# A change to a kernel

A Trainium2 kernel in raw Bass. Each change is traced through the code before it is run; then its result is given, and at the end why.

## The inputs

From the reference program:

~~~python
kernel_name = 'mk_decoder_postln_d2_seqx_r4_a55b09'
~~~

The reference program's inputs, by name, type and shape:

~~~text
x: float32 [4, 1024, 256]
ctx_1024: float32 [4, 77, 256]
L0_attn_rel_pos: float32 [1]
L0_attn_Wq: float32 [256, 256]
L0_attn_Wk: float32 [256, 256]
L0_attn_Wv: float32 [256, 256]
L0_attn_Wo: float32 [256, 256]
L0_xattn_W_out: float32 [256, 256]
L0_xattn_b_out: float32 [256]
L0_ffn_router_w: float32 [256, 64]
L0_ffn_router_b: float32 [64]
L0_ffn_w1: float32 [64, 256, 64]
L0_ffn_b1: float32 [64, 64]
L0_ffn_w2: float32 [64, 64, 256]
L0_ffn_b2: float32 [64, 256]
L0_ffn_sw1: float32 [2, 256, 512]
L0_ffn_sb1: float32 [2, 512]
L0_ffn_sw2: float32 [2, 512, 256]
L0_ffn_sb2: float32 [2, 256]
L1_attn_w_q: float32 [64, 256]
L1_attn_w_k: float32 [64, 256]
L1_attn_w_v: float32 [64, 256]
L1_attn_w_o: float32 [256, 64]
L1_attn_gate: float32 [1]
L1_attn_memory: float32 [64, 64]
L1_attn_memory_norm: float32 [64]
L1_xattn_W_q: float32 [256, 256]
L1_xattn_W_k: float32 [256, 256]
L1_xattn_W_v: float32 [256, 256]
L1_xattn_W_o: float32 [256, 256]
L1_xattn_b_o: float32 [256]
L1_ffn_router_w: float32 [8, 256]
L1_ffn_w_gate: float32 [8, 512, 256]
L1_ffn_w_up: float32 [8, 512, 256]
L1_ffn_w_down: float32 [8, 256, 512]
~~~

## The kernel

This version passes the check below. Parts that the changes do not touch are left out, as marked.

~~~python
from contextlib import ExitStack
import numpy as np
import concourse.bass as bass
from concourse import mybir
F32 = mybir.dt.float32
ALU = mybir.AluOpType
ACT = mybir.ActivationFunctionType
AX = mybir.AxisListType
P = 128
NB, SEQ, DM = 4, 1024, 256
NT = NB * SEQ
KC = DM // P
# ... lines 13 to 18 left out
STEPS = SEQ // P
# ... lines 20 to 22 left out
E1, H1, K1 = 8, 512, 2
# ... lines 24 to 28 left out
UNITS = ES * HS // P
# ... lines 30 to 37 left out
        self.place, turn = {}, {r: 0 for r in rings}
        for job, ring in jobs:
# ... lines 40 to 43 left out
def take(nc, sems, name):
    sems.append(nc.alloc_semaphore(name))
# ... lines 46 to 56 left out
class SharedExperts:
    def __init__(self, nc, ctx, sems):
        def sb(name, shape):
            return ctx.enter_context(nc.sbuf_tensor(f"shared_{name}", shape, F32))
# ... lines 61 to 108 left out
class Rest:
    def __init__(self, nc, ctx, link):
        self.nc, self.link, self.begun = nc, link, False
        self.ones = ctx.enter_context(nc.sbuf_tensor("rest_ones", [P, 2, NB], F32))
    def __call__(self, pool):
        step = Step(pool, self.link)
        if not self.begun:
            self.begun = True
# ... lines 117 to 123 stand in the diff
        for stage, ahead, part in sequence:
            if 0 <= n - ahead < STEPS:
                order.append((stage, n - ahead, part))
    return order
def with_units(order):
    behind = {("wout", STEPS - 1, 1): 2, ("x2t", STEPS - 1, 1): 1, ("rt", STEPS - 1, 0): 2, ("rank", STEPS - 1, 0): 1,
              ("b2", STEPS - 1, 1): 2}
    out, unit = [], 0
    for job in order:
        out.append(job)
        for _ in range(behind.get(job, 0)):
            out.append(("unit", unit, 0))
            unit += 1
    assert unit == UNITS
    return out
def with_late(order):
    behind = [("x0t", 0, 1), ("sig", 0, 0)]
    for i in range(4):
        behind += [("x1t", i, 1), ("q", i, 1), ("mx", i, 1), ("mx", i, 3)]
    behind = behind[:STEPS * K0 + 1 - LATE - 3]
    out, n = [], STEPS * K0 + 1 - len(behind)
    for job in order:
        out.append(job)
        if job in behind:
# ... lines 148 to 153 stand in the diff
    ("wo", 1, 0), ("wo", 1, 1), ("put", 3, 0), ("v", 0, 0), ("v", 0, 1), ("ln1", 1, 0),
    ("wout", 2, 0), ("wout", 2, 1), ("cwt", 3, 0), ("put", 3, 1), ("qk", 0, 0), ("x1t", 1, 0), ("x1t", 1, 1),
    ("mx", 1, 0), ("ln2", 2, 0), ("qk", 0, 1), ("b2", 3, 0), ("b2", 3, 1), ("mx", 1, 1), ("res", 1, 0), ("put", 3, 2),
    ("qk", 0, 2), ("x2t", 2, 0), ("x2t", 2, 1), ("mx", 1, 2), ("put", 3, 3), ("qk", 0, 3), ("mx", 1, 3), ("put", 3, 4),
    ("kt", 0, 0), ("ret", 0, 0), ("kt", 0, 1), ("put", 3, 5), ("mt", 1, 0), ("rt", 2, 0), ("put", 3, 6), ("put", 3, 7),
    ("sc", 1, 0), ("mix", 0, 0), ("top", 2, 0), ("ret", 0, 1), ("pv", 1, 0), ("sc", 1, 1), ("mix", 0, 1), ("up", 0, 0),
    ("rank", 2, 0), ("sc", 1, 2), ("pv", 1, 1), ("sc", 1, 3), ("pv", 1, 2), ("pv", 1, 3),
]
SEQUENCE1 = [
    ("kvt", 1, 0), ("mt", 3, 0), ("wo", 2, 0), ("wo", 2, 1), ("sc", 3, 0), ("ln2", 4, 0), ("num", 1, 0), ("num", 1, 1),
    ("rank", 5, 0), ("sc", 3, 1), ("x2t", 4, 0), ("ln1", 2, 0), ("x2t", 4, 1), ("pv", 3, 0), ("sc", 3, 2), ("pv", 3, 1),
    ("put", 5, 0), ("x1t", 2, 0), ("x1t", 2, 1), ("rt", 4, 0), ("top", 4, 0), ("sc", 3, 3), ("pv", 3, 2), ("q", 2, 0),
    ("pv", 3, 3), ("q", 2, 1), ("x0t", 0, 0), ("x0t", 0, 1), ("mx", 2, 0), ("wout", 3, 0), ("mx", 2, 1), ("lqk", 0, 0),
    ("up", 1, 0), ("sig", 0, 0), ("mx", 2, 2), ("lv", 0, 0), ("ct", 1, 0), ("tri", 0, 0), ("tri", 0, 1), ("mx", 2, 3),
    ("wout", 3, 1),
]
def attention_phase(nc, sems, shared, layer, d, src, src_t, dst, dst_t, experts, prefetch, lists, slots, weights, page_ends,
# ... lines 171 to 177 stand in the diff
    E = experts
    R, K = (R0, K0) if first else (R1, K1)
    TS = NB * P
    with ExitStack() as ctx:
        def sb(name, shape, dt=F32):
            return ctx.enter_context(nc.sbuf_tensor(f"{name}_{layer}", shape, dt))
# ... lines 184 to 186 left out
        psum = {k: ctx.enter_context(nc.psum_tensor(f"bank{k}_{layer}", [P, 512], F32)) for k in range(4)}
        psum["w"] = wide
# ... lines 189 to 196 left out
        wout = sb("wout", [P, KC, DM])
        bout = sb("bout", [P, DM])
        router = sb("router", [P, KC, E])
        half = sb("half", [P, NB])
        eps = sb("eps", [P, NB])
        minus = sb("minus", [P, NB])
# ... lines 203 to 208 left out
        mv = sb("mv", [P, 2, NB, 2])
        rs = sb("rs", [P, 2, 4, NB])
# ... lines 211 to 219 left out
        x2t = sb("x2t", [P, KC, TS])
        lg = sb("lg", [P, NB, E])
        ex = sb("ex", [P, NB, E])
        top8 = sb("top8", [P, NB, 8])
        tsum = sb("tsum", [P, 2, NB])
        nmax = sb("nmax", [P, NB])
        before = sb("before", [P, P])
# ... lines 227 to 232 left out
        late = sb("late", [P, NB, E])
# ... lines 234 to 237 left out
        place = sb("place", [P, NB, E])
        slot = sb("slot", [P, NB, K])
        if first:
# ... lines 241 to 261 left out
            rest = sb("rest", [P, NB, E])
# ... lines 263 to 266 left out
        else:
# ... lines 268 to 280 left out
            sig = sb("sig", [P, 2, 2, P])
# ... lines 282 to 302 left out
        mv_done = [sem("mv1_done"), sem("mv2_done")]
        rstd = [sem("rstd1"), sem("rstd2")]
# ... lines 305 to 320 left out
        else:
            gate_exp = sem("gate_exp")
            sig_done = sem("sig_done")
            comb_done = sem("comb_done")
        def filled(eng, job):
# ... lines 326 to 331 stand in the diff
        def empties(ins, job):
            ins.then_inc(free[plan.place[job][0]], 1)
        def col(t):
            return t.rearrange("(c p) n -> p c n", p=P)
        def blanks(i):
# ... lines 337 to 343 left out
        others = [(causal[:], d["causal"]), (wout[:], col(d["wout"])), (bout[:], d["bout"]), (router[:], col(d["router"])),
                  (before[:], d["before"]), (ones_sq[:], d["ones_sq"])]
        context = (ctx_t, d["ctx_t"].rearrange("b (c p) n -> p b c n", p=P))
        if first:
# ... lines 348 to 352 left out
            loads += [(wo[:], col(d["wo"])),
                      (router_b[:], d["router_b"].broadcast_to([P, E])), (b2[:], d["b2"]),
# ... lines 355 to 373 left out
        def _(sp):
# ... lines 375 to 399 left out
            for n in range(STEPS + 3 if first else 0):
                for k, at in clearing(n):
                    sp.dma_start(lists[at * CLEAR * R0:(at + 1) * CLEAR * R0, :].rearrange("(p t) n -> p t n", p=P),
                                 zero[:].unsqueeze(1).broadcast_to([P, CLEAR * R0 // P, DM])).then_inc(blank[k], 16)
# ... lines 404 to 414 left out
                if 0 <= n - 2 < STEPS:
                    emptied(sp, ("x2t", n - 2, 0))
                    emptied(sp, ("x2t", n - 2, 1))
                    for b in range(NB):
                        at = b * SEQ + (n - 2) * P
                        sp.dma_start(dst_t[:, at:at + P].rearrange("(c p) n -> p c n", p=P),
                                     x2t[:, :, b * P:(b + 1) * P]).then_inc(sent_cols, 16)
# ... lines 422 to 436 left out
                if 0 <= n - 2 < STEPS:
# ... lines 438 to 440 left out
                    sp.dma_start(route[n - 2, 0], place[:].rearrange("p b e -> p (b e)")).then_inc(sent_place, 16)
# ... lines 442 to 457 left out
            if first:
                sp.wait_ge(sent_cols, 64 * STEPS)
                sp.wait_ge(sent_place, 16 * STEPS)
                sp.wait_ge(sent_cw, 16 * STEPS)
# ... lines 462 to 475 stand in the diff
            begin_here(pool)
            nc.gpsimd.memset(half[:], -0.5)
            nc.gpsimd.memset(minus[:], -1.0)
            nc.gpsimd.memset(eps[:], LN_EPS).then_inc(pool_ready, 1)
# ... lines 480 to 484 left out
            if first:
                for n in range(ES):
                    nc.gpsimd.tensor_tensor(b2[:], b2[:], sb2[0:E, n], ALU.add).then_inc(pool_ready, 1)
                    pool.wait_ge(pool_ready, POOL_READY - 1 + n)
            for stage, i, part_no in order:
                if stage == "late":
                    late_on_pool(pool, i)
                if stage == "ln1":
                    norm_scale(0, i)
                if stage == "ln1" and not first:
                    pool.wait_ge(x1_done, NB * (i + 1))
                    if i >= ahead:
                        emptied(pool, ("wout", i - ahead, 1))
# ... lines 498 to 504 stand in the diff
                        pool.wait_ge(blank[i], 16 * len(blanks(i)))
                    elif part_no > 2 or i >= STEPS - 2:
                        shared.rest(pool)
                    b, at = part_no // 2, 4 * (part_no % 2)
                    for k in range(at, at + 4):
                        pool.indirect_dma_start(
                            out=lists, out_offset=bass.IndirectOffsetOnAxis(ap=slots[:, b, i, k:k + 1], axis=0),
                            in_=z2[i % 3][:, b, :], in_offset=None).then_inc(scattered[i % 3], 16)
# ... lines 513 to 519 stand in the diff
                                out=lists, out_offset=bass.IndirectOffsetOnAxis(ap=slots[:, b, i, k:k + 1], axis=0),
                                in_=x2[:, i % 2, b, :], in_offset=None).then_inc(scattered[i % 2], 16)
            if first:
                pool.wait_ge(blank[STEPS - 1], 16 * len(blanks(STEPS - 1)))
        @block.scalar
        def _(act):
# ... lines 526 to 533 left out
            for job in order:
                stage, i, p = job
                pair = slice(2 * p, 2 * p + 2)
                if stage == "unit":
# ... lines 538 to 544 left out
                if stage in ("x0t", "x1t", "x2t"):
                    out = {"x0t": xt, "x1t": x1t, "x2t": x2t}[stage]
                    ps = filled(act, job)
                    if stage == "x2t" and first and i:
# ... lines 549 to 565 left out
                if stage == "q":
                    move(qt[:, p], filled(act, job)[:], job)
                if stage == "mt":
                    move(peak_t[:], filled(act, job)[:], job)
                if stage == "sc":
# ... lines 571 to 577 stand in the diff
                    ps = filled(act, job)
                    move(cwt[:], ps[0:E], job)
                if stage == "ln1":
                    act.wait_ge(rstd[0], i + 1)
                    for b in range(NB):
# ... lines 583 to 593 stand in the diff
        @block.vector
        def _(dve):
            step = Step(dve, shared.dve_step)
            made = [0]
            def make(ins):
# ... lines 599 to 601 left out
            def norm_sums(which, job, z, residual):
                stage, i, p = job
                if first or stage == "wout":
                    of = slice(2 * p, 2 * p + 2)
                    numbers = (2 * p, 2 * p + 1)
                else:
                    of = slice(p, NB, 2)
                    numbers = (p, p + 2)
                ps = filled(dve, job)
                empties(nc.vector.tensor_tensor(z[:, of], ps[:].rearrange("p (b n) -> p b n", b=2), residual[:, of],
                                                ALU.add), job)
                emptied(dve, job)
                nc.vector.bn_stats(stats[:, which, numbers[0]], z[:, numbers[0]])
                step(nc.vector.bn_stats(stats[:, which, numbers[1]], z[:, numbers[1]]))
                nc.vector.bn_aggr(mv[:, which, numbers[0]], stats[:, which, numbers[0]])
                nc.vector.bn_aggr(mv[:, which, numbers[1]], stats[:, which, numbers[1]]).then_inc(mv_done[which], 1)
# ... lines 618 to 672 left out
            for job in order:
# ... lines 674 to 678 left out
                if stage == "res":
                    dve.wait_ge(x1_done, NB * (i + 1))
                    nc.vector.tensor_tensor(x1b[:, i % ahead], x[:, i % 2], bout[:].unsqueeze(1).broadcast_to([P, NB, DM]),
                                            ALU.add).then_inc(x1b_done, 1)
# ... lines 683 to 758 left out
                if stage == "pv":
# ... lines 760 to 765 left out
                    for h in range(2):
                        ins = nc.vector.tensor_tensor(
                            ratio[:].rearrange("p (c t h e) -> p h c t e", c=KC, t=4, h=2)[:, h],
                            turned[:].rearrange("p (c h t e) -> p h c t e", c=KC, h=2, t=4)[:, h, :, :, 0:XD],
                            rden[:].rearrange("p (c h t) -> p h c t", c=KC, h=2)[:, h].unsqueeze(3)
                            .broadcast_to([P, KC, 4, XD]), ALU.mult)
# ... lines 772 to 774 left out
                if stage == "rt":
                    ps = filled(dve, job)
                    logits = ps[:, 0:NB * E].rearrange("p (b e) -> p b e", b=NB)
                    if first:
                        empties(nc.vector.tensor_tensor(lg[:], logits, router_b[:].unsqueeze(1)
                                                        .broadcast_to([P, NB, E]), ALU.add), job)
# ... lines 781 to 783 left out
                    step(nc.vector.tensor_reduce(nmax[:], lg[:], AX.X, ALU.max))
                    nc.vector.tensor_tensor(lg[:], lg[:], nmax[:].unsqueeze(2).broadcast_to([P, NB, E]),
                                            ALU.subtract).then_inc(lg_done, 1)
                if stage == "top":
                    dve.wait_ge(ex_done, i + 1)
# ... lines 789 to 797 stand in the diff
                    step(nc.vector.tensor_scalar(chosen[:], rest[:], 0.0, None, ALU.is_lt))
                    step(nc.vector.tensor_tensor(rest[:], chosen[:], ex[:], ALU.mult))
                    if i:
                        dve.wait_ge(sent_cw, 16 * i)
                    nc.vector.tensor_tensor(cw[:], rest[:], tsum[:, 1].unsqueeze(2).broadcast_to([P, NB, E]),
                                            ALU.mult).then_inc(cw_done, 1)
                    for b in range(NB):
                        ins = nc.vector.tensor_tensor(counts[:, b + 1], counts[:, b], chosen[:, b], ALU.add)
# ... lines 806 to 808 left out
                if stage == "top" and not first:
                    for b in range(NB):
                        ins = nc.vector.max_index(top_u[:, b], top8[:, b], ex[:, b])
                    step(ins)
                    step(nc.vector.tensor_copy(top_i[:].rearrange("p (b k) -> p b k", b=NB), top_u[:, :, 0:K1]))
# ... lines 814 to 827 stand in the diff
                    ends = page_ends[:, i]
                    step(nc.vector.tensor_scalar(pages_i[:, 0], ps[:, NB * E:(NB + 2) * E]
                                                 .rearrange("p (a e) -> p a e", a=2), float(R - 1), None, ALU.add))
                    step(nc.vector.tensor_scalar(pages_i[:, 1], pages_i[:, 0], R.bit_length() - 1, None,
                                                 ALU.logical_shift_right))
                    step(nc.vector.tensor_copy(pages[:], pages_i[:, 1]))
                    nc.vector.tensor_scalar(book[:, 3], pages[:, 0], float(R), None, ALU.mult)
                    step(nc.vector.tensor_tensor(book[:, 0], pages[:, 1], pages[:, 0], ALU.subtract))
                    step(nc.vector.tensor_tensor_scan(ends, ones_row[:], book[:, 0],
                                                      page_ends[:, i - 1, E - 1:E] if i else 0.0, ALU.mult, ALU.add))
                    step(nc.vector.tensor_tensor(book[:, 1], ends, book[:, 0], ALU.subtract))
                    step(nc.vector.tensor_tensor(book[:, 1], book[:, 1], pages[:, 0], ALU.subtract))
                    step(nc.vector.scalar_tensor_tensor(out=book[:, 2], in0=book[:, 1], scalar=float(R),
                                                        in1=base[:], op0=ALU.mult, op1=ALU.subtract))
                    if first and i:
                        dve.wait_ge(sent_place, 16 * i)
                    nc.vector.tensor_tensor(place[:], ranks, base[:].unsqueeze(1).broadcast_to([P, NB, E]), ALU.add)
                    empties(nc.vector.tensor_tensor(late[:], ranks, book[:, 3].unsqueeze(1)
                                                    .broadcast_to([P, NB, E]), ALU.is_ge), job)
                    emptied(dve, job)
                    step(nc.vector.scalar_tensor_tensor(out=book[:, 1], in0=book[:, 0], scalar=0.0,
                                                        in1=book[:, 2], op0=ALU.is_gt, op1=ALU.mult))
                    step(nc.vector.tensor_tensor(base[:], base[:], book[:, 1], ALU.add))
# ... lines 851 to 858 left out
                    else:
                        step(nc.vector.tensor_tensor(placed[:], hot[:],
                                                     place[:].unsqueeze(2).broadcast_to([P, NB, K1, E]), ALU.mult))
                        step(nc.vector.tensor_reduce(slot[:], placed[:], AX.X, ALU.add))
# ... lines 863 to 866 left out
                if stage == "b2":
# ... lines 868 to 870 left out
                    pair = slice(2 * p, 2 * p + 2)
                    empties(nc.vector.tensor_tensor(x2s[:, pair], ps[:].rearrange("p (b n) -> p b n", b=2),
                                                    z2[i % 3][:, pair], ALU.add), job)
        @block.tensor
        def _(pe):
            mm, tr = nc.tensor.matmul, nc.tensor.transpose
            def take_bank(job):
                k, use = plan.place[job]
                if use:
                    pe.wait_ge(free[k], use)
                return psum[k]
            def fills(ins, job):
                ins.then_inc(full[plan.place[job][0]], 1)
            def quarter(r):
# ... lines 885 to 890 stand in the diff
            else:
                pe.wait_ge(consts, CONSTS)
                for b in range(NB):
                    out = take_bank(("key", b, 0))
                    for g in range(KC):
                        for c in range(KC):
                            mm(out[:, g * CTX:(g + 1) * CTX], wk[:, c, g * P:(g + 1) * P], ctx_t[:, b, c],
                               start=c == 0, stop=c == KC - 1)
                    for c in range(KC):
                        ins = mm(out[0:CTX, DM:2 * DM], ctx_t[:, b, c], wv[:, c], start=c == 0, stop=c == KC - 1)
                    fills(ins, ("key", b, 0))
# ... lines 902 to 905 left out
            for job in order:
# ... lines 907 to 909 left out
                if first and job == ("mx", 0, 0):
                    pe.wait_ge(ready, READY)
                if stage == "unit":
                    if i == 0:
                        emptied(pe, ("sc", STEPS - 1, NB - 1))
# ... lines 915 to 920 stand in the diff
                    if p:
                        continue
                    outs = [take_bank((stage, i, h)) for h in range(2)]
                else:
                    out = take_bank(job)
                if stage == "qk":
                    pe.wait_ge(xt_in[i % 2], 64 * (i // 2 + 1))
                    for c in range(KC):
                        ins = mm(out[:], wqk[:, c, p * P:(p + 1) * P], xt[:, i % 2, c], start=c == 0, stop=c == KC - 1)
                    fills(ins, job)
                if stage == "v":
                    pe.wait_ge(xt_in[i % 2], 64 * (i // 2 + 1))
                    for bb in range(2):
                        for c in range(KC):
                            ins = mm(out[:, bb * DM:(bb + 1) * DM], xt[:, i % 2, c, toks(2 * p + bb)], wv[:, c],
                                     start=c == 0, stop=c == KC - 1)
                    fills(ins, job)
                if stage == "kt":
                    for a in range(2, 4):
                        emptied(pe, ("qk", i, a))
                    for bb in range(2):
                        for c in range(KC):
                            ins = tr(out[:, (bb * KC + c) * P:(bb * KC + c + 1) * P], qk[:, 2 + c, toks(2 * p + bb)],
# ... lines 944 to 955 left out
                if stage == "mix":
# ... lines 957 to 959 left out
                    for bb in range(2):
                        b = 2 * p + bb
                        for g in range(2):
# ... lines 963 to 966 left out
                            for r in range(4):
                                h = 4 * g + r
                                of = (r * 4 + bb * 2 + g) * P
# ... lines 970 to 991 left out
                if stage in ("x0t", "x1t", "x2t"):
# ... lines 993 to 996 left out
                    for bb in range(2):
                        b = 2 * p + bb
                        of = x[:, i % 2, b] if stage != "x2t" else z2[i % 3][:, b] if first else x2[:, i % 2, b]
# ... lines 1000 to 1089 left out
                if stage == "sc":
                    emptied(pe, ("mt", i, 0))
                    for n in range(4):
                        c, h = n // 2, n % 2
                        for r in range(4):
                            mm(out[0:CTX, r, n * P:(n + 1) * P], keys[quarter(r), p, c, h * CTX:(h + 1) * CTX],
                               qt[quarter(r), c, toks(p)], start=True, stop=False, skip_group_check=True)
                        for r in range(4):
                            ins = mm(out[0:CTX, r, n * P:(n + 1) * P], sel[quarter(r), n], peak_t[quarter(r), toks(p)],
                                     start=False, stop=True, skip_group_check=True)
                    fills(ins, job)
                if stage == "pv":
                    emptied(pe, ("sc", i, p))
                    for c in range(KC):
                        for h in range(2):
                            at = (c * 2 + h) * P
                            for r in range(4):
                                of = (r * 4 + c * 2 + h) * P
                                ins = mm(out[quarter(r), at:at + P], vals[:, p, c * 8 + 2 * r + h],
                                         pt[0:CTX, p % 2, of:of + P], start=True, stop=True)
                    fills(ins, job)
                if stage == "wout":
                    pe.wait_ge(att_done, NB * i + 2 * p + 2)
                    for bb in range(2):
                        for c in range(KC):
                            ins = mm(out[:, bb * DM:(bb + 1) * DM], att_t[:, c, toks(2 * p + bb)], wout[:, c],
                                     start=c == 0, stop=c == KC - 1)
# ... lines 1117 to 1128 stand in the diff
                    ins = mm(out[:, 0:NB * E], ones_sq[:], counts[:, 0:NB].rearrange("p b e -> p (b e)"), start=False,
                             stop=True)
                    ins = mm(out[:, NB * E:(NB + 2) * E].rearrange("p (a e) -> p a e", a=2), ones_sq[:],
                             counts[:, 0::NB], start=True, stop=True)
                    fills(ins, job)
                if stage == "cwt":
                    pe.wait_ge(cw_done, i + 1)
                    for b in range(NB):
                        ins = tr(out[0:E, toks(b)], cw[:, b], ident[:])
                    fills(ins, job)
                if stage == "b2":
                    emptied(pe, ("cwt", i, 0))
                    for bb in range(2):
                        ins = mm(out[:, bb * DM:(bb + 1) * DM], cwt[:, toks(2 * p + bb)], b2[:], start=True, stop=True)
                    fills(ins, job)
# ... lines 1144 to 1149 left out
        return ([(sent_rows[k], 16 * len(range(k, STEPS, 2))) for k in range(2)] + [(slot_done, STEPS)],
                [(scattered[k], 16 * NB * K1 * len(range(k, STEPS, 2))) for k in range(2)])
# ... lines 1152 to 1156 left out
def feed_order():
    begun = -(-PAGES_OF_STEP[0] // 4)
    order, unit, eighth, weigh, to_send = [], [UNITS], [0], [0], []
# ... lines 1160 to 1176 left out
    def weights(n):
# ... lines 1178 to 1202 left out
def feed_phase(nc, sems, shared_sems, d, w1, w_in, lists, page_ends, results, slots, weights, last_x2, last_slots, src, src_t, dst,
# ... lines 1204 to 1207 left out
    order = feed_order()
    with ExitStack() as ctx:
        def sb(name, shape, dt=F32):
            return ctx.enter_context(nc.sbuf_tensor(f"e_{name}", shape, dt))
        def sem(name):
            return take(nc, sems, f"e_{name}")
        def bank(name):
            return ctx.enter_context(nc.psum_tensor(f"e_{name}", [P, 512], F32))
# ... lines 1216 to 1240 left out
        half, eps, stats, mv = sums_memory
        consts2 = sem("consts2")
        w2_in = sem("w2_in")
        put = sem("put")
        plan = sem("plan")
# ... lines 1246 to 1259 left out
        stats_done, mv_done, ve_done, rstd = sem("stats_done"), sem("mv_done"), sem("ve_done"), sem("rstd")
# ... lines 1261 to 1275 left out
        def scale(pool, s):
            pool.wait_ge(mv_done, s + 1)
            nc.gpsimd.tensor_tensor(mv[:, s % 2, :, 2], mv[:, s % 2, :, 1], eps[:], ALU.add).then_inc(ve_done, 1)
            pool.wait_ge(ve_done, s + 1)
            nc.gpsimd.tensor_tensor(mv[:, s % 2, :, 3], mv[:, s % 2, :, 2], half[:], ALU.pow).then_inc(rstd, 1)
# ... lines 1281 to 1288 left out
        def gather(pool, c):
# ... lines 1290 to 1299 left out
            if c:
                shared_sems.rest(pool)
# ... lines 1302 to 1308 left out
        def add_up(dve, n):
# ... lines 1310 to 1322 left out
            if k == K0 - 1:
                dve.wait_ge(summed, n + 1)
                if s:
                    dve.wait_ge(mv_done, s)
# ... lines 1327 to 1334 left out
                ins.then_inc(mv_done, 1)
        def norm(dve, n):
            dve.wait_ge(rstd, n + 1)
# ... lines 1338 to 1356 left out
        def _(sp):
# ... lines 1358 to 1381 left out
            shared = 2
            for kind, n in order:
                if kind == "quad":
                    if n == 0:
                        for of_before, count in put_before:
                            sp.wait_ge(of_before, count)
                        sp.wait_ge(put, 16 * NB * K0)
# ... lines 1389 to 1413 left out
        def _(pool):
            of_last, count = placed
            pool.wait_ge(of_last, count)
            for b in range(NB):
                for k in range(K0):
                    if k % 4 == 0:
                        shared_sems.rest(pool)
                    pool.indirect_dma_start(
                        out=lists, out_offset=bass.IndirectOffsetOnAxis(ap=last_slots[:, b, k:k + 1], axis=0),
                        in_=last_x2[:, b, :], in_offset=None).then_inc(put, 16)
            begin_here(pool)
            nc.gpsimd.memset(half[:], -0.5)
            nc.gpsimd.memset(eps[:], LN_EPS).then_inc(ready, 1)
# ... lines 1427 to 1462 left out
        def _(dve):
            step = [0]
            def work(ins):
                step[0] += 1
                ins.then_inc(plan, 1)
                dve.wait_ge(plan, step[0])
# ... lines 1469 to 1496 left out
            def begin():
# ... lines 1498 to 1501 left out
                nc.vector.tensor_copy(w2[:].rearrange("p (g q) n -> p q g n", q=2)[:, :, :, DM], b1[:]).then_inc(plan, 1)
                dve.wait_ge(plan, PLANNED + 1)
                dve.wait_ge(w_in, 16)
                stage(0)
            for kind, n in order:
# ... lines 1507 to 1511 left out
                if kind == "weigh":
                    s, part = n // 6, n % 3
                    pair = slice(n % 6 // 3 * 2, n % 6 // 3 * 2 + 2)
                    place, cw = (routed[:, a].rearrange("p (b e) -> p b e", b=NB)[:, pair] for a in range(2))
                    if n:
                        dve.wait_ge(weighed, n)
                    else:
                        dve.wait_ge(put, 16 * NB * K0)
# ... lines 1520 to 1543 left out
        def _(pe):
            mm, tr = nc.tensor.matmul, nc.tensor.transpose
# ... lines 1546 to 1576 left out
            for kind, n in order:
                if kind == "unit":
# ... lines 1579 to 1583 left out
                    if n == PLAN_BEHIND:
                        begin_here(pe)
                        pe.wait_ge(consts2, 16 * len(loads2))
                        pe.wait_ge(plan, PLANNED - 1)
# ... lines 1588 to 1590 left out
                if kind == "quad":
                    if n == 0:
                        pe.wait_ge(plan, PLANNED)
# ... lines 1594 to 1605 left out
def gated_order():
    at = {}
    def put(T, item):
# ... lines 1609 to 1624 left out
    order = []
# ... lines 1626 to 1628 left out
def gated_phase(nc, sems, shared, d, wg, wu, w_in, lists, page_ends, results, slots, weights, src, dst, block, over,
# ... lines 1630 to 1634 left out
    order = gated_order()
    with ExitStack() as ctx:
        def sb(name, shape, dt=F32):
            return ctx.enter_context(nc.sbuf_tensor(f"d_{name}", shape, dt))
        def sem(name):
            return take(nc, sems, f"d_{name}")
        def bank(name):
            return ctx.enter_context(nc.psum_tensor(f"d_{name}", [P, 512], F32))
# ... lines 1643 to 1660 left out
        mv = sb("mv", [P, 4, 4])
        half = sb("half", [P, 1])
        eps = sb("eps", [P, 1])
        wd = sb("wd", [P, E1 * HC, DM])
        consts, wd_in = sem("consts"), sem("wd_in")
        plan = sem("plan")
# ... lines 1667 to 1675 left out
        summed, mv_done, ve_done, rstd = sem("summed"), sem("mv_done"), sem("ve_done"), sem("rstd")
# ... lines 1677 to 1728 left out
        def _(pool):
            begin_here(pool)
            nc.gpsimd.memset(half[:], -0.5)
            nc.gpsimd.memset(eps[:], LN_EPS).then_inc(shared.ready, 1)
            pool.wait_ge(shared.ready, 2)
# ... lines 1734 to 1744 left out
            def scale(u):
                pool.wait_ge(mv_done, u + 1)
                nc.gpsimd.tensor_tensor(mv[:, u % 4, 2:3], mv[:, u % 4, 1:2], eps[:], ALU.add).then_inc(ve_done, 1)
                pool.wait_ge(ve_done, u + 1)
                nc.gpsimd.tensor_tensor(mv[:, u % 4, 3:4], mv[:, u % 4, 2:3], half[:], ALU.pow).then_inc(rstd, 1)
# ... lines 1750 to 1772 left out
        def _(dve):
            step = [0]
            links = Step(dve, shared.dve_step)
            def work(ins):
                step[0] += 1
                ins.then_inc(plan, 1)
                dve.wait_ge(plan, step[0])
# ... lines 1780 to 1787 left out
            dve.wait_ge(shared.turned, 2)
# ... lines 1789 to 1803 left out
            for kind, n in order:
                if kind == "tile":
# ... lines 1806 to 1811 left out
                    nc.vector.tensor_tensor(h[:, n % 2], gate[:, n % 2], up[n % 2][:], ALU.mult).then_inc(h_done, 1)
# ... lines 1813 to 1816 left out
                if kind == "sum":
# ... lines 1818 to 1821 left out
                    dve.wait_ge(got[n % NG], 16 * K1 * (n // NG + 1))
# ... lines 1823 to 1825 left out
                    nc.vector.scalar_tensor_tensor(out=sum_of, in0=picked[:, n % NG, 1], scalar=weights[:, b, s, 1:2],
                                                   in1=sum_of, op0=ALU.mult, op1=ALU.add).then_inc(summed, 1)
# ... lines 1828 to 1831 left out
                    nc.vector.bn_aggr(mv[:, n % 4, 0:2], stats[:, n % 2]).then_inc(mv_done, 1)
                if kind == "norm":
                    s, b = n // NB, n % NB
                    dve.wait_ge(rstd, n + 1)
                    nc.vector.tensor_scalar(acc[:, s % NA, b], acc[:, s % NA, b], mv[:, n % 4, 0:1], mv[:, n % 4, 3:4],
                                            ALU.subtract, ALU.mult).then_inc(out_done, 1)
        @block.tensor
        def _(pe):
            mm, tr = nc.tensor.matmul, nc.tensor.transpose
# ... lines 1841 to 1874 left out
            pe.wait_ge(plan, PLANNED - 1)
            tr(hp[0:1, 0:P], of_page[:], ident[:]).then_inc(shared.turned, 1)
            rows_in(0)
            pe.wait_ge(plan, PLANNED)
# ... lines 1879 to 1885 left out
def decoder(nc, a, out):
# ... lines 1887 to 1895 left out
    layer0.update(wq=a["L0_wq"], wk=a["L0_wk"], wv=a["L0_wv"], wo=a["L0_wo"], wout=a["L0_wout"], bout=a["L0_bout"],
                  router=a["L0_router"], router_b=a["L0_router_b"], b2=a["L0_b2"], sb2=a["L0_sb2"],
                  sw1=a["L0_sw1"], sw2=a["L0_sw2"], sb1=a["L0_sb1"])
    layer1 = {k: a[k] for k in ("ident", "head_mask", "ctx_t", "causal", "iota", "before", "ones_sq")}
    layer1.update(wq1=a["L1_mq"], wk1=a["L1_mk"], wv1=a["L1_mv"], wo1=a["L1_mo"], gate=a["L1_gate"],
                  memory=a["L1_memory"], mem_norm=a["L1_norm"], mem_norm_rows=a["L1_norm_rows"],
                  wq=a["L1_wq"], wk=a["L1_wk"], wv=a["L1_wv"], wout=a["L1_wout"], bout=a["L1_bout"],
                  router=a["L1_router"])
    with ExitStack() as ctx:
# ... lines 1905 to 1919 left out
        sums_memory = [ctx.enter_context(nc.sbuf_tensor(f"sums_{name}", shape, F32)) for name, shape in (
            ("half", [P, NB]), ("eps", [P, NB]), ("stats", [P, NB, 6]), ("mv", [P, 2, NB, 4]))]
        shared = Shared(nc, sems)
        shared.rest = Rest(nc, ctx, shared.pool_step)
        experts = SharedExperts(nc, ctx, sems)
        with nc.Block() as block:
            over, put_before, placed = attention_phase(
                nc, sems, shared, 0, layer0, a["x"], a["x_t"], res1, res1_t, E0, load_layer0, lists0, slots0, weights0, page_ends0,
                halves[1], route0, block, units=experts)
            last_x2 = halves[1][:, 6144:7168].rearrange("p (b n) -> p b n", b=NB)
            over, kept, late_on_pool, late_on_vector = feed_phase(
                nc, sems, shared, dict(w2=a["L0_w2"], b1=a["L0_b1"], ident=a["ident"], tile_no=a["dest"]), as_cols[0], w_in, lists0, page_ends0, results0,
                       slots0, weights0, last_x2, slots0[:, :, STEPS - 1], res1, res1_t, mid, halves[1], route0,
                       block, over, put_before, placed, sums_memory, experts)
            over, put_before = attention_phase(
                nc, sems, shared, 1, layer1, mid.rearrange("(b s) n -> b s n", b=NB), None, res2, None, E1, load_layer1,
                        lists0, slots1, weights1, page_ends1, block=block, over=over, kept=kept,
                            late_on_pool=late_on_pool, late_on_vector=late_on_vector, units=experts)
            gated_phase(nc, sems, shared, dict(wd=a["L1_wd"], ident=a["ident"], tile_no=a["dest"]), as_cols[0], as_cols[1], w_in,
# ... lines 1939 to 1999 left out
~~~

## The check

Each version is built for the chip and then run in the instruction-level simulator with its race detector on. The run must end, and the outputs must be finite and agree with the reference within bounds. A version can fail by a data race, a semaphore race, a deadlock, NaN or inf, wrong values, a read of memory that it has not written, or a refusal by the build. The simulator fills memory that was never written with NaN and refuses most reads of bytes that still belong to an earlier tile.

## Change 1, to the kernel above

~~~diff
--- before.py
+++ after.py
@@ -117,7 +117,7 @@
             step(self.nc.gpsimd.memset(self.ones[:], 1.0))
         step(self.nc.gpsimd.tensor_tensor(self.ones[:, 1], self.ones[:, 0], self.ones[:, 0], ALU.pow))
 WIDE = ("ret", "mx", "sc")
-MARKS = ("ln1", "ln2", "res", "top", "put", "sig", "late", "unit")
+MARKS = ("ln1", "ln2", "res", "top", "put", "sig", "late", "unit", "rt2")
 def steady(sequence):
     order = []
     for n in range(STEPS + max(ahead for _, ahead, _ in sequence)):
@@ -148,6 +148,14 @@
             out.append(("late", n, 0))
             n += 1
     return out
+def with_end(order):
+    n = STEPS - 1
+    start = order.index(("rt", n - 1, 0))
+    end = [("rt", n - 1, 0), ("sc", n, 3), ("wout", n, 0), ("top", n - 1, 0), ("pv", n, 2), ("pv", n, 3), ("ln2", n, 0),
+           ("wout", n, 1), ("x2t", n, 0), ("rank", n - 1, 0), ("ln2", n, 1), ("rt", n, 0), ("x2t", n, 1), ("rt2", n, 0),
+           ("put", n - 1, 0), ("top", n, 0), ("rank", n, 0), ("put", n, 0)]
+    assert sorted(order[start:] + [("ln2", n, 1), ("rt2", n, 0)]) == sorted(end), order[start:]
+    return order[:start] + end
 def bank_jobs(order):
     return [(job, "wide" if job[0] in WIDE else "narrow") for job in order if job[0] not in MARKS]
 SEQUENCE0 = [
@@ -171,7 +179,7 @@
                     spare=None, route=None, block=None,
                     over=(), kept=(), late_on_pool=None, late_on_vector=None, units=None):
     first = layer == 0
-    order = with_units(steady(SEQUENCE0)) if first else with_late(steady(SEQUENCE1))
+    order = with_units(steady(SEQUENCE0)) if first else with_end(with_late(steady(SEQUENCE1)))
     prep_jobs = [] if first else [(("key", b, 0), "narrow") for b in range(NB)]
     plan = Banks(prep_jobs + bank_jobs(order), {"wide": ["w"], "narrow": [0, 1, 2, 3]}, shared.uses)
     score_scale = 1.0 if first else float(XD) ** -0.5
@@ -326,6 +334,8 @@
             k, use = plan.place[job]
             eng.wait_ge(full[k], use + 1)
             return psum[k]
+        def halved(i):
+            return not first and i == STEPS - 1
         def emptied(eng, job):
             k, use = plan.place[job]
             eng.wait_ge(free[k], use + 1)
@@ -462,14 +472,14 @@
         @block.gpsimd
         def _(pool):
             step = Step(pool, shared.pool_step)
-            def norm_scale(which, i):
-                var, mean = mv[:, which, :, 1], mv[:, which, :, 0]
-                pool.wait_ge(mv_done[which], 2 * (i + 1))
-                step(nc.gpsimd.tensor_tensor(rs[:, which, 0], var, eps[:], ALU.add))
-                nc.gpsimd.tensor_tensor(rs[:, which, 2], mean, minus[:], ALU.mult)
-                step(nc.gpsimd.tensor_tensor(rs[:, which, 1], rs[:, which, 0], half[:], ALU.pow))
-                nc.gpsimd.tensor_tensor(rs[:, which, 3], rs[:, which, 2], rs[:, which, 1], ALU.mult)\
-                    .then_inc(rstd[which], 1)
+            def norm_scale(which, i, of=slice(0, NB), pairs=2):
+                var, mean = mv[:, which, of, 1], mv[:, which, of, 0]
+                ve, rstds, less, shift = (rs[:, which, k, of] for k in range(4))
+                pool.wait_ge(mv_done[which], 2 * i + pairs)
+                step(nc.gpsimd.tensor_tensor(ve, var, eps[:, of], ALU.add))
+                nc.gpsimd.tensor_tensor(less, mean, minus[:, of], ALU.mult)
+                step(nc.gpsimd.tensor_tensor(rstds, ve, half[:, of], ALU.pow))
+                nc.gpsimd.tensor_tensor(shift, less, rstds, ALU.mult).then_inc(rstd[which], 1)
             if not first:
                 for n in range(LATE, LATE + 3):
                     late_on_pool(pool, n)
@@ -498,7 +508,10 @@
                     nc.gpsimd.tensor_tensor(x1b[:, i % ahead], x[:, i % 2], bout[:].unsqueeze(1).broadcast_to([P, NB, DM]), ALU.add)\
                         .then_inc(x1b_done, 1)
                 if stage == "ln2":
-                    norm_scale(1, i)
+                    if halved(i):
+                        norm_scale(1, i, slice(2 * part_no, 2 * part_no + 2), part_no + 1)
+                    else:
+                        norm_scale(1, i)
                 if stage == "put" and first and i < STEPS - 1:
                     if part_no == 0:
                         pool.wait_ge(slot_done, i + 1)
@@ -513,7 +526,9 @@
                 if stage == "put" and not first:
                     pool.wait_ge(slot_done, i + 1)
                     for b in range(NB):
-                        if b == 2:
+                        if b == 2 and halved(i):
+                            shared.rest(pool)
+                        elif b == 2:
                             pool.wait_ge(scattered[i % 2], 16 * (NB * K1 * (i // 2) + b * K1))
                         for k in range(K1):
                             pool.indirect_dma_start(
@@ -571,7 +586,7 @@
                     ps = filled(act, job)
                     empties(nc.scalar.activation(pt[0:CTX, p % 2].rearrange("k (j n) -> k j n", j=4), ps[0:CTX],
                                                  ACT.Exp, scale=score_scale), job)
-                if stage == "rt":
+                if stage == ("rt2" if halved(i) else "rt"):
                     act.wait_ge(lg_done, i + 1)
                     nc.scalar.activation(ex[:], lg[:], ACT.Exp).then_inc(ex_done, 1)
                 if stage == "cwt":
@@ -583,11 +598,11 @@
                         nc.scalar.activation(x[:, i % 2, b], x[:, i % 2, b], ACT.Identity, bias=rs[:, 0, 3, b:b + 1],
                                              scale=rs[:, 0, 1, b:b + 1]).then_inc(x1_done, 1)
                 if stage == "ln2":
-                    act.wait_ge(rstd[1], i + 1)
+                    act.wait_ge(rstd[1], i + 1 + p)
                     if not first and i >= 2:
                         act.wait_ge(scattered[i % 2], 16 * NB * K1 * (i // 2))
                         act.wait_ge(sent_rows[i % 2], 16 * (i // 2))
-                    for b in range(NB):
+                    for b in range(2 * p, 2 * p + 2) if halved(i) else range(NB):
                         nc.scalar.activation(z2[i % 3][:, b] if first else x2[:, i % 2, b], z2[i % len(z2)][:, b], ACT.Identity,
                                              bias=rs[:, 1, 3, b:b + 1], scale=rs[:, 1, 1, b:b + 1])\
                             .then_inc(x2_done, 1)
@@ -789,9 +804,9 @@
                     for b in range(NB):
                         ins = nc.vector.max(top8[:, b], ex[:, b])
                     step(ins)
-                    step(nc.vector.tensor_reduce(tsum[:, 0], top8[:, :, 0:8 if first else K1], AX.X, ALU.add))
+                if stage == "top" and first:
+                    step(nc.vector.tensor_reduce(tsum[:, 0], top8[:, :, 0:8], AX.X, ALU.add))
                     step(nc.vector.reciprocal(tsum[:, 1], tsum[:, 0]))
-                if stage == "top" and first:
                     for b in range(NB):
                         ins = nc.vector.match_replace(rest[:, b], top8[:, b], ex[:, b], -1.0)
                     step(ins)
@@ -814,14 +829,16 @@
                     step(nc.vector.tensor_tensor(hot[:].rearrange("p b k e -> p (b k) e"),
                                                  iota[:].unsqueeze(1).broadcast_to([P, NB * K1, E]),
                                                  top_i[:].unsqueeze(2).broadcast_to([P, NB * K1, E]), ALU.is_equal))
-                    nc.vector.tensor_tensor(weights[:, :, i, :], top8[:, :, 0:K1],
-                                            tsum[:, 1].unsqueeze(2).broadcast_to([P, NB, K1]), ALU.mult)
                     step(nc.vector.tensor_tensor(chosen[:], hot[:, :, 0], hot[:, :, 1], ALU.add))
                     for b in range(NB):
                         ins = nc.vector.tensor_tensor(counts[:, b + 1], counts[:, b], chosen[:, b], ALU.add)
                         if b < NB - 1:
                             step(ins)
                     ins.then_inc(mask_done, 1)
+                    step(nc.vector.tensor_reduce(tsum[:, 0], top8[:, :, 0:K1], AX.X, ALU.add))
+                    step(nc.vector.reciprocal(tsum[:, 1], tsum[:, 0]))
+                    nc.vector.tensor_tensor(weights[:, :, i, :], top8[:, :, 0:K1],
+                                            tsum[:, 1].unsqueeze(2).broadcast_to([P, NB, K1]), ALU.mult)
                 if stage == "rank":
                     ps = filled(dve, job)
                     ranks = ps[:, 0:NB * E].rearrange("p (b e) -> p b e", b=NB)
@@ -885,6 +902,13 @@
                 return slice(32 * r, 32 * (r + 1))
             def toks(b):
                 return slice(b * P, (b + 1) * P)
+            def route_rows(out, i, rows, last):
+                for b in rows:
+                    for c in range(KC):
+                        ins = mm(out[:, b * E:(b + 1) * E], x2t[:, c, toks(b)], router[:, c], start=c == 0,
+                                 stop=c == KC - 1)
+                if last:
+                    fills(ins, ("rt", i, 0))
             begin_here(pe)
             if first:
                 pe.wait_ge(consts_soon, 16 * len(soon))
@@ -915,6 +939,9 @@
                     units.inward(nc, pe, i, wide[:, 0])
                     if i:
                         units.outward(nc, pe, i - 1, [wide[:, 1], wide[:, 2]])
+                if stage == "rt2":
+                    emptied(pe, ("x2t", i, 1))
+                    route_rows(psum[plan.place[("rt", i, 0)][0]], i, range(2, NB), True)
                 if stage in MARKS:
                     continue
                 if stage in ("tri", "num") or (stage == "wo" and not first):
@@ -1117,12 +1144,9 @@
                     fills(ins, job)
                 if stage == "rt":
                     emptied(pe, ("x2t", i, 0))
-                    emptied(pe, ("x2t", i, 1))
-                    for b in range(NB):
-                        for c in range(KC):
-                            ins = mm(out[:, b * E:(b + 1) * E], x2t[:, c, toks(b)], router[:, c], start=c == 0,
-                                     stop=c == KC - 1)
-                    fills(ins, job)
+                    if not halved(i):
+                        emptied(pe, ("x2t", i, 1))
+                    route_rows(out, i, range(2 if halved(i) else NB), not halved(i))
                 if stage == "rank":
                     pe.wait_ge(mask_done, i + 1)
                     mm(out[:, 0:NB * E], before[:], chosen[:].rearrange("p b e -> p (b e)"), start=True, stop=False)
~~~

### Trace

1. The hunks in order.
- `MARKS` gains "rt2", a job with no PSUM bank.
- `with_end` replaces the layer 1 tail from ("rt", 6, 0) on.
- `order` uses it for layer 1 only.
- `halved(i)` is true for layer 1, i = 7.
- `norm_scale` takes a batch slice and a pair count (`mv`, `rs`, `eps`, `minus`, `half`, `mv_done`, `rstd`).
- Pool `ln2` runs in two halves at i = 7.
- Pool `put` at i = 7 replaces a `scattered` wait with `shared.rest`.
- ACT moves the Exp to "rt2" at i = 7; `ln2` waits `i + 1 + p` and covers a pair.
- DVE `top`: layer 1 moves the `tsum` reduce, the reciprocal and `weights` behind `mask_done`.
- PE: `route_rows`, the "rt2" branch, and `rt` in two parts.

2. Does the assertion in `with_end` hold? In `steady(SEQUENCE1)`, trip 10 from rt on gives rt6, top6, sc7.3, pv7.2, pv7.3, wout7.0, wout7.1. Trip 11 gives ln2 7, rank6, x2t7.0, x2t7.1, put6, rt7, top7. Trip 12 gives rank7, put7. That is 16 jobs. The late jobs hang on x0t 0, sig 0, x1t and q of i below 4, and mx of i below 3, all earlier. The new list has 18 entries: the same 16 plus ("ln2", 7, 1) and ("rt2", 7, 0). The sorted lists agree.

3. wout7.0 now stands before pv7.2. Can PE wait for ever? It waits `att_done` at 28 + 0 + 2 = 30. pv7.0 and pv7.1 precede rt6 in every queue. The increment of `att_done` is in left-out lines, but sc and pv carry p as the batch (`toks(p)`, `keys[..., p, ...]`), and a threshold of `2 * p + 2` fits one increment per pv. After pv7.1 the count is 30. The product reads `toks(0)` and `toks(1)` of `att_t`; pv7.2 concerns other columns.

4. `pt`: sc7.3 writes half 1, last read by pv7.1. PE issues sc7.3 after pv7.1, and matmuls complete in program order, so `full` for sc7.3 covers the read. pv7.2 reads half 0. Unchanged in effect.

5. Banks. Reading the narrow ring as round robin, rt6 a, wout7.0 b, pv7.2 c, pv7.3 d, wout7.1 a, x2t7.0 b, rank6 c, rt7 d, x2t7.1 a, rank7 b. Each reuse waits on a job that its consumer reaches earlier. rt7 keeps d over x2t7.1, which uses a. `Banks` itself is left out, but only ("rt", 7, 0) stays open, and only one narrow job is taken while it does.

6. Cross-engine order. DVE: rt6, wout7.0, top6, pv7.2, pv7.3, wout7.1, rank6, rt7, top7, rank7. ACT: Exp6, sc7.3, ln2 7.0, x2t7.0, ln2 7.1, x2t7.1, rt2. Pool: ln2 7.0, ln2 7.1, put6, put7. PE: rt6, sc7.3, wout7.0, pv7.2, pv7.3, wout7.1, x2t7.0, rank6, rt7, x2t7.1, rt2, rank7. DVE rt7 waits for `full`, which comes from rt2, which needs x2t7.1 emptied by ACT (ACT takes all three transposes in its own branch). ACT does not need DVE's rt7 before that. Its Exp7 waits `lg_done` 8 after x2t7.1. No cycle.

7. Does PE x2t7.0 wait for all four `x2_done` increments? If it waited for 32, ACT would stand at x2t7.0 before ln2 7.1, and PE would wait for ln2 7.1: a cycle. The deciding lines (993 to 996, 1000 on) are left out. ACT increments per batch and the neighbouring `wout` waits with `2 * p + 2`; that form would ask for 30. It stays open as the main risk.

8. Counts. `mv_done[1]`: 14 after i = 6; wout7.0 makes 15, wout7.1 makes 16. `2 * i + pairs` is 15 and 16. `norm_sums` for wout uses batches 2p and 2p+1, which match `slice(2 * part_no, ...)`. `rstd[1]`: 7, then 8 and 9; ACT waits 8 and 9. For every other step p is 0 and `i + 1` stays. Slices `eps[:, of]`, `rs[:, which, k, of]` are [P, 2] in SBUF and legal on Pool.

9. Can Pool overwrite `rs` of step 6 while ACT reads it, now that it starts at 15? `mv_done` 15 follows wout7.0 on PE, which follows x2t6.1. That transpose reads x2 rows ACT produced with `rs` of step 6, so those reads are over. The same chain covers `mv` and `z2`. The second half writes columns 2:4 while ACT reads 0:2, and DVE writes `mv` and `z2` in 2:4 while the others read 0:2: disjoint bytes.

10. `x2` slot 1: ACT ln2 waits `scattered[1]` at 16·8·3 = 384 (puts 1, 3, 5) and `sent_rows[1]` at 48. put5 lies before the tail. Both halves can pass.

11. Routing in halves. rt7 awaits x2t7.0 and writes columns of batches 0 and 1; rt2 awaits x2t7.1 and writes batches 2 and 3 in the same bank. The later `start` clears written bits over the bank but not data, as the Trainium skill's PSUM page says, and every group of two matmuls closes before the next starts. DVE reads only after `fills`. ACT writing x2t columns of pair 1 does not meet PE reading pair 0, and rt6 precedes x2t7.0 on PE, so old columns are free.

12. put7: the removed wait asked `scattered[1]` for 448, covering the first four scatters of put7. Did it protect data? No SBUF bytes are rewritten between; slot rows differ; the returned total of 512 is still awaited through `over`. `shared.rest` uses `ones`, filled in layer 0, and the same link that `norm_scale` shares with it in layer 0. Outstanding scatters are few beside the 32 in `feed_phase`, which puts one rest per four.

13. DVE `top`. Layer 0 keeps the order max, reduce, reciprocal, match_replace. In layer 1, `top8` is stepped before `max_index`; the reduce and reciprocal are stepped before `weights`. `weights` itself is not stepped, but rank's stepped DVE work follows on the same engine before `slot_done`, also for i = 7. The next writes of `top8` and `tsum` come after those steps. `chosen` is stepped before the counts. top7 rewrites `chosen` after DVE rank6 has seen PE's fill. `lg` for rt7 comes after top6 has seen `ex_done` 7; `ex` for step 7 comes after top6's reads through `lg_done` 8.

14. Names: `route_rows` uses `mm`, `fills`, `toks`, all in scope; the "rt2" branch precedes `continue`. Layer 0 emits no "rt2".

15. Weighing: no race, wrong count or unwritten read is found in printed lines. The riskiest new access is Pool's early write of `rs` at `mv_done` 15, closed by PE's order of x2t6.1 before wout7.0. The remaining doubt is the unseen `x2_done` wait of x2t7.0, which would hang if it asked for the full step. The forecast is a pass.

Verdict before the run: it passes the check (chance of passing: 79 in 100).

### Result

The version passed the check. It also gave the right result on a Trainium2 chip.

## Why change 1 passed

A near version deadlocked:

~~~text
DeadlockException: Deadlock detected!
simulate(): machine quiescent with 35 timeline(s) still parked — deadlock:
  core 0 I-21366: parked on SemWait { wait: SyncWait { sync_type: semaphore, id: 213, ant_name: Some("slot_done_1"), wait_mode: sem_ge_imm, wait_value: Some(8), wait_reg: None }, receive_overhead_ns: 8 }
  core 0 I-21812: parked on SemWait { wait: SyncWait { sync_type: semaphore, id: 208, ant_name: Some("lg_done_1"), wait_mode: sem_ge_imm, wait_value: Some(8), wait_reg: None }, receive_overhead_ns: 8 }
[cut]
~~~

From that version to this one:

~~~diff
--- before.py
+++ after.py
@@ -587,5 +587,5 @@
                     empties(nc.scalar.activation(pt[0:CTX, p % 2].rearrange("k (j n) -> k j n", j=4), ps[0:CTX],
                                                  ACT.Exp, scale=score_scale), job)
-                if stage == "rt":
+                if stage == ("rt2" if halved(i) else "rt"):
                     act.wait_ge(lg_done, i + 1)
                     nc.scalar.activation(ex[:], lg[:], ACT.Exp).then_inc(ex_done, 1)
~~~

The easiest place to break was the Exp of layer 1's last step. For i = 7 the router product is split: `rt` fills batches 0 and 1, and "rt2" fills 2 and 3 after `emptied(pe, ("x2t", i, 1))`. Only `route_rows(..., True)` then reaches `fills(ins, ("rt", i, 0))`. `with_end` puts ("x2t", 7, 1) between ("rt", 7, 0) and ("rt2", 7, 0).

ACT must therefore copy x2t 7.1 before it waits for `lg_done` 8. The line `if stage == ("rt2" if halved(i) else "rt"):` ensures that.

The near version had `if stage == "rt":`. The message shows a park on `lg_done_1` >= 8; in the printed code only ACT waits on `lg_done`, here at ("rt", 7, 0). From the code, x2t 7.1 was then never copied, PE stayed at its `emptied` in "rt2", DVE's `filled` for rt 7 never passed, and `lg_done` stayed at 7. The parked wait `slot_done_1` >= 8 is likely Pool's put 7, further down the chain. The PE and DVE waits are not in the uncut part of the message. The rule comes from the code: an in-order queue must not wait for a result whose producer needs a later job of that same queue.

The trace in hindsight. The forecast was right. Step 6 decided it: it orders ACT as x2t7.1 then rt2 and places Exp7's wait for `lg_done` 8 after the copy, exactly what the near version lacked. One statement is false: step 12 says that the total of 512 on `scattered[1]` is awaited through `over`. The `return` of `attention_phase` puts the `scattered` counts in its second list, which `decoder` binds to `put_before`; `over` holds `sent_rows` and `slot_done`. The verdict did not turn on that name. Recounted: 16 old jobs plus 2 make 18; `att_done` 28 + 2 = 30; `scattered[1]` 384, 448 and 512. The pass settles step 7's open doubt: the unprinted wait before x2t7.0 cannot need ln2 7.1. Step 3 (where `att_done` rises), step 5 (round robin in `Banks`) and step 9 (PE's wait for x2 rows) also rested on left-out lines. Step 12's view that few scatters are outstanding was partly a judgement; the simulator and chip runs passed.

To carry over. When a job is split so that its second half waits on another engine's later copy, check on every in-order queue that runs that copy, or a job the copy needs, that each wait for the whole job's result stands behind that copy or job, not at the position of the first half.
